# A change to a kernel

A Trainium2 kernel in Tile for eight cores. Each change is traced through the code before it is run; then its result is given, and at the end why.

## The inputs

From the reference program:

~~~python
kernel_name = 'mk_macaron_d1_jaxref_r8_874bb7'
~~~

The reference program's inputs, by name, type and shape, before any split over the cores:

~~~text
L0_attn_x: bfloat16 [4, 512, 128]
L0_attn_attn_W: bfloat16 [128, 256]
L0_attn_attn_b: bfloat16 [256]
L0_attn_freq_W: bfloat16 [256, 64]
L0_attn_freq_b: bfloat16 [64]
L0_attn_out_W: bfloat16 [128, 128]
L0_attn_out_b: bfloat16 [128]
L0_attn_proj_W: bfloat16 [128, 128]
L0_attn_proj_b: bfloat16 [128]
L0_attn_identity: bfloat16 [128]
L0_ffn_norm_weight: bfloat16 [128]
L0_ffn_router_w: bfloat16 [8, 128]
L0_ffn_router_b: bfloat16 [8]
L0_ffn_fc1_w: bfloat16 [8, 512, 128]
L0_ffn_fc1_b: bfloat16 [8, 512]
L0_ffn_fc2_w: bfloat16 [8, 128, 512]
L0_ffn_fc2_b: bfloat16 [8, 128]
~~~

## The kernel

This version passes the check below. Lines that stand in the diff are not repeated here, as marked.

~~~python
# ... lines 1 to 3 stand in the diff
F32 = mybir.dt.float32
BF = mybir.dt.bfloat16
F16 = mybir.dt.float16
I32 = mybir.dt.int32
I16 = mybir.dt.int16
ALU = mybir.AluOpType
ACT = mybir.ActivationFunctionType
AX = mybir.AxisListType
ALL = [list(range(8))]
PASSES = 4
NT1 = 33.0
TURN = 65536.0
SCALE = TURN / (2.0 * math.pi)
MAGIC = 12582912.0
def input_shard_spec():
    e8 = ("core_a", "core_b", "hbm")
    return {
        "L0_attn_x": (("core_a", "core_b"), None, None),
        "L0_ffn_fc1_w": (e8, None, None),
        "L0_ffn_fc1_b": (e8, None),
        "L0_ffn_fc2_w": (e8, None, None),
        "L0_ffn_fc2_b": (e8, None),
    }
def kernel(tc, ins, outs):
# ... lines 28 to 37 stand in the diff
        def bcast(dst, src, pattern, stream, kind="repeat"):
            with tc.collective(replica_groups=ALL, shared_outs=[dst], sems=1, stream=stream) as cc:
                (recv,) = cc.sems
                inc = cc.remote_dma_broadcast_einops(dst, src, remote_sem=recv, **{kind: pattern})
                cc.wait_inc(recv, inc, acquire=[dst])
        def col(ap):
            return ap.rearrange("(p o) -> p o", o=1)
# ... lines 45 to 79 stand in the diff
        nc.sync.dma_start(out=bv[:], in_=ins["L0_attn_attn_b"][128:256].partition_broadcast(128))
        obr = T("obr", [128, 128], BF)
        nc.sync.dma_start(out=obr[:], in_=ins["L0_attn_out_b"][:].partition_broadcast(128))
        pw = T("pw", [128, 128], BF)
        nc.sync.dma_start(out=pw[:], in_=ins["L0_attn_proj_W"][:, :])
        pbr = T("pbr", [128, 128], BF)
        nc.sync.dma_start(out=pbr[:], in_=ins["L0_attn_proj_b"][:].partition_broadcast(128))
        idb = T("idb", [128, 128], BF)
        G_.memset(idb[:], 0.0)
        G_.affine_select(out=idb[:], in_=idb[:], compare_op=ALU.not_equal, fill=1.0,
                         base=0, pattern=[[-1, 128]], channel_multiplier=1)
        xid32 = T("xid32", [128, 129], F32)
        G_.memset(xid32[:], 0.0)
        G_.affine_select(out=xid32[:], in_=xid32[:], compare_op=ALU.not_equal, fill=1.0,
                         base=1, pattern=[[-1, 129]], channel_multiplier=1)
        id32 = xid32[:, 1:129]
        eps10 = T("eps10", [128, 1])
        V.memset(eps10[:], 1e-10)
        eps5 = T("eps5", [128, 1])
        V.memset(eps5[:], 1e-5)
# ... lines 100 to 105 stand in the diff
        class Banks:
            def __init__(self, name):
                self.pool = tc.psum_pool(name=name, bufs=1, reuse_waits="tile")
                self.ps = self.pool.__enter__()
            def r(self):
                return self.ps.tile([128, 512], F32, name="r", bufs=2)
            def tr(self, n=128):
                return self.r()[:, 0:n // 2].bitcast(BF)
            def one(self, name):
                return self.ps.tile([128, 512], F32, name=name)
            def close(self):
                self.pool.__exit__(None, None, None)
        B = Banks("psm")
        wrT = T("wrT", [128, 8])
        nwf = T("nwf", [128, 1])
        x0b = T("x0b", [128, 2, 128], BF)
        V.tensor_copy(x0b[:], xa[:].rearrange("p (k r) c -> p k r c", r=2)[:, :, bass.ds(par, 1), :]
                      .rearrange("p k o c -> p k (o c)"))
        def stats(tag, xin, mul, eps):
            st = T("st" + tag, [128, 2, 6])
            mv = T("mv" + tag, [128, 2, 2])
            bs = T("bs" + tag, [128, 2])
            rs = T("rs" + tag, [128, 2])
            for t in range(2):
                V.bn_stats(out=st[:, t, :], in_=xin[t])
            for t in range(2):
                V.bn_aggr(out=mv[:, t, :], in_=st[:, t, :])
# ... lines 133 to 192 stand in the diff
        G_.tensor_copy(nwf[:], nw[:])
        G_.tensor_copy(f1bf[:], f1b[:])
        for k in range(4):
            pt = B.tr()
            P.transpose(pt, f1w[:, k, :], idb[:])
# ... lines 198 to 204 stand in the diff
        G_.affine_select(out=gs[:], in_=gs[:], compare_op=ALU.is_ge, fill=0.0, base=3,
# ... lines 206 to 235 stand in the diff
        G_.memset(s16[:], 0.0)
        for q in range(3):
# ... lines 238 to 244 stand in the diff
                V.tensor_tensor(out=pk[:, q + 1, :], in0=pk[:, q, :], in1=pb[:, 16 * q:16 * q + 16], op=ALU.subtract)
# ... lines 246 to 252 stand in the diff
                P.matmul(pz[:, c * 128:(c + 1) * 128], lhsT=sel[:, c, :], rhs=zT[:], start=True, stop=True)
# ... lines 254 to 259 stand in the diff
                    return T("%s%d" % (name, it) + tag, [128, 1], dt)
                cnt = tl("cnt", dt=F16)
                V.tensor_scalar(out=junk[:], in0=pz[:], scalar1=thr[:, 0:1], scalar2=None, op0=ALU.is_ge,
                                op1=ALU.add, accum_out=cnt[:])
# ... lines 264 to 276 stand in the diff
                else:
                    n = tl("n")
                    V.tensor_scalar(out=jk[:], in0=pc, scalar1=256.0, scalar2=None, op0=ALU.is_ge,
                                    op1=ALU.add, accum_out=n[:])
                    if it < PASSES - 1:
                        thr = tl("thr")
                        V.scalar_tensor_tensor(out=thr[:], in0=n[:], scalar=w33[:, 0:1], in1=base[:],
                                               op0=ALU.mult, op1=ALU.add)
                    V.scalar_tensor_tensor(out=nlo[:], in0=n[:], scalar=w33[:, 0:1], in1=lo[:],
                                           op0=ALU.mult, op1=ALU.add)
                    if it < PASSES - 1:
                        V.tensor_scalar(out=nw33[:], in0=w33[:], scalar1=1.0 / NT1, scalar2=None, op0=ALU.mult)
                lo, w33 = nlo, nw33
                if it < PASSES - 2:
                    wn, base = tl("wn"), tl("base")
                    V.tensor_scalar(out=wn[:], in0=jf[:], scalar1=1.0 / NT1, scalar2=None, op0=ALU.mult)
                    V.scalar_tensor_tensor(out=base[:], in0=wn[:], scalar=w33[:, 0:1], in1=lo[:],
                                           op0=ALU.mult, op1=ALU.add)
# ... lines 295 to 308 stand in the diff
        wqf = T("wqf", [128, 128], BF)
        wmf = T("wmf", [128, 128], BF)
        bqf = T("bqf", [128, 128])
        brz = T("brz", [128, 128], BF)
        bru = T("bru", [128, 128], BF)
        brp = T("brp", [128, 128], BF)
# ... lines 315 to 324 stand in the diff
            pt = B.tr()
            P.transpose(pt, src, idb[:])
            S.copy(dst[:], pt)
        for lhs, dst in ((awT, wqf), (owT, wmf)):
            pm = B.r()[:, 0:128]
            P.matmul(pm, lhsT=lhs[:], rhs=wf2, start=True, stop=True)
# ... lines 331 to 337 stand in the diff
        pm = B.r()[:, 0:128]
# ... lines 339 to 350 stand in the diff
        for h in range(2):
            V.tensor_scalar(out=acc[:, h * 64:(h + 1) * 64], in0=pm[:, 0:64], scalar1=em[:, 0:1], scalar2=SCALE,
                            op0=ALU.mult, op1=ALU.mult)
        V.scalar_tensor_tensor(out=acc[:], in0=hib[:], scalar=em[:, 2:3], in1=acc[:], op0=ALU.mult, op1=ALU.add)
        V.scalar_tensor_tensor(out=acc[:], in0=lob[:], scalar=em[:, 3:4], in1=acc[:], op0=ALU.mult, op1=ALU.add)
        mcol = T("mcol", [128, 1])
        V.tensor_scalar(out=mcol[:], in0=em[:, 1:2], scalar1=MAGIC, scalar2=None, op0=ALU.mult)
        V.tensor_scalar(out=idr[:], in0=acc[:], scalar1=mcol[:, 0:1], scalar2=None, op0=ALU.add)
        shm = T("shm", [128, 128], BF)
# ... lines 360 to 368 stand in the diff
                for k in range(4):
                    ph = B.ps.tile([128, 1024], F32, name="ph", bufs=2)
                    for hf in range(2):
                        P.matmul(ph[:, hf * 512:(hf + 1) * 512], lhsT=f1T[:, k, :],
                                 rhs=xall[t][:, hf * 4:(hf + 1) * 4, :], start=True, stop=True)
                    last = S.activation(out=hT[:, k, :], in_=ph[:], func=ACT.Gelu, bias=f1bf[:, k:k + 1])
                hTs.append(hT)
            yr = []
            for t in range(2):
                hT = hTs[t]
                ye = T("ye%d" % t + tag, [128, 8, 128], BF)
                pys = [B.r()[:].rearrange("p (r f) -> p r f", r=4) for g in range(2)]
                for g in range(2):
                    P.matmul(pys[g], lhsT=on1, rhs=f2z[:], start=True, stop=False)
                for k in range(4):
                    for g in range(2):
                        for i in range(4):
                            r = 4 * g + i
                            P.matmul(pys[g][:, i, :], lhsT=hT[:, k, r * 128:(r + 1) * 128], rhs=f2T[:, k, :],
                                     start=False, stop=(k == 3 and i == 3))
                if t == 0:
# ... lines 390 to 402 stand in the diff
            cb = T("cb" + tag, [128, 2, 8], BF)
            V.tensor_tensor(out=cb[:], in0=ms[:], in1=p[:].rearrange("p e t -> p t e"), op=ALU.mult)
            dg = T("dg" + tag, [128, 2, 2, 128, 4], BF)
            rg = T("rg" + tag, [128, 2])
# ... lines 407 to 473 stand in the diff
        xt2 = [T("xt2%d" % t, [128, 128]) for t in range(2)]
        nxt = [None, None]
        def const(step, t):
            pf = pse.tile([128, 128], F32, name="pf%d" % t, bufs=2)[:]
            if step == 0:
                w = win0[:] if t == 0 else win[:, 128:256]
            else:
                sh = (1 - t) if step == 1 else 1 << (step - 2)
                w = win[:, 128 - sh:256 - sh]
            P.matmul(pf, lhsT=idr[:], rhs=w, start=True, stop=False)
            nxt[t] = pf
        yT = T("yT", [128, 2, 128], BF)
        with tc.manual_schedule(engines={ET.PE, ET.Activation, ET.DVE}):
            for t in range(2):
                const(0, t)
            for step in range(9):
                newU, newD = [None, None], [None, None]
                for t in range(2):
                    pf = nxt[t]
                    if step == 0:
                        P.matmul(pf, lhsT=half(ub0, t), rhs=idb[:], start=False, stop=False)
                        P.matmul(pf, lhsT=half(uap, t), rhs=(shm if t == 0 else idb)[:], start=False, stop=True)
                    else:
                        src, sh = (1 - t, 1 - t) if step == 1 else (t, 1 << (step - 2))
                        P.matmul(pf, lhsT=half(U[t], 1), rhs=D[t][:], start=False, stop=False)
                        P.matmul(pf[:, sh:128], lhsT=half(U[src], 0), rhs=D[src][:, 0:128 - sh], start=False, stop=True)
                    zz = pse.tile([128, 128], F32, name="zz%d" % t)[:]
# ... lines 501 to 506 stand in the diff
                    P.matmul(zz, lhsT=s[:], rhs=ow[:], start=False, stop=True)
                    pzz[t] = zz
                    if step < 8:
                        P.matmul(uu, lhsT=s[:], rhs=wmf[:], start=False, stop=True)
                        const(step + 1, t)
                        us = sb.tile([128, 2, 2, 64], BF, name="us%d" % t, bufs=2)
                        S.copy(us[:], uu.rearrange("p (a f) -> p a f", a=2).unsqueeze(2).to_broadcast([128, 2, 2, 64]))
# ... lines 514 to 520 stand in the diff
                    V.tensor_scalar(out=me[:], in0=m[:], scalar1=1e-6, scalar2=None, op0=ALU.add)
                    r = sb.tile([128, 1], F32, name="r%d" % t, bufs=2)
                    V.reciprocal(out=r[:], in_=me[:])
                    R[t] = r
                    if step < 8:
                        d = sb.tile([128, 128], BF, name="d%d" % t, bufs=2)
                        V.tensor_scalar(out=d[:], in0=idb[:], scalar1=r[:, 0:1], scalar2=None, op0=ALU.mult)
                        newD[t] = d
                    else:
                        yy = T("yy%d" % t, [128, 128], BF)
                        V.scalar_tensor_tensor(out=yy[:], in0=zz, scalar=r[:, 0:1], in1=vv[:, t, :],
                                               op0=ALU.mult, op1=ALU.mult)
                        pzz[t] = yy
                U, D = newU, newD
# ... lines 535 to 565 stand in the diff
            every = T("every%d" % t, [128, 8, 128], BF)
            bcast(every[:], x3[:, t, :], "R p f -> S p R f", "o%d" % t)
            ev = every[:].rearrange("p (b r) c -> p b (r c)", r=2)
            for h in range(2):
                (nc.sync if h else nc.scalar).dma_start(out=ov[:, 2 * h:2 * h + 2, t, :], in_=ev[:, 2 * h:2 * h + 2])
~~~

## The check

Each version is built for the chip and then run in the instruction-level simulator with its race detector on. The run must end, and the outputs must be finite and agree with the reference within bounds. A version can fail by a data race, a semaphore race, a deadlock, NaN or inf, wrong values, a read of memory that it has not written, or a refusal by the build. The simulator fills memory that was never written with NaN and refuses most reads of bytes that still belong to an earlier tile. Tile gives a tile its slot at its first write; tiles of one tag take their slots in the order in which the code first writes them, while other ready work may be reordered; a deadlock over slots is found when the kernel is built. The race detector takes semaphore waits and drains, with what follows from them, as order. Queue order serves between TensorE's matmuls and transposes, except in the row-tile case below; on another engine it does not order a compute instruction's write after an earlier compute instruction's read, whatever the distance. It also counts as data races, when nothing orders them, two engines on one PSUM bank and 32-partition quadrant, reads included; two matmuls from different row tiles of one tiling mode into one bank and quadrant; and two Pool instructions in which different Q7 cores both read or both write the same 16 partitions, the cores being counted from each operand's start partition. A wait on an engine's compute instruction covers its earlier compute instructions. Most reads of SBUF or PSUM bytes last written under another tensor's name are refused, padding included.

## Change 1, to the kernel above

~~~diff
--- before.py
+++ after.py
@@ -1,3 +1,4 @@
+import contextlib
 import math
 import concourse.bass as bass
 from concourse import mybir
@@ -28,10 +29,12 @@
     nc = tc.nc
     x = ins["L0_attn_x"]
     V, S, G_, P = nc.vector, nc.scalar, nc.gpsimd, nc.tensor
+    ET = mybir.EngineType
+    LNEXP = "natural_log_exp_and_others"
+    S.preload_act_table_set(LNEXP)
     vpid = V.partition_id()
     par = V.snap(vpid % 2)
     pair = V.snap(vpid // 2)
-    LNEXP = "natural_log_exp_and_others"
     with tc.sbuf_pool(name="sb", bufs=1) as sb:
         def T(name, shape, dt=F32):
             return sb.tile(shape, dt, name=name)
@@ -45,35 +48,33 @@
         xa = T("xa", [128, 4, 128], BF)
         nc.sync.dma_start(out=xa[:], in_=x[0].rearrange("(p r) c -> p r c", r=4))
         wr8 = T("wr8", [8, 128], BF)
-        S.dma_start(out=wr8[:], in_=ins["L0_ffn_router_w"][:, :])
+        nc.sync.dma_start(out=wr8[:], in_=ins["L0_ffn_router_w"][:, :])
         nw8 = T("nw8", [8, 128], BF)
         nc.sync.dma_start(out=nw8[:], in_=ins["L0_ffn_norm_weight"][:].partition_broadcast(8))
         f1w = T("f1w", [128, 4, 128], BF)
-        S.dma_start(out=f1w[:], in_=ins["L0_ffn_fc1_w"][0].rearrange("(k p) h -> p k h", p=128))
+        S.dma_start(out=f1w[:], in_=ins["L0_ffn_fc1_w"][0].rearrange("(p k) h -> p k h", k=4))
         rb = T("rb", [128, 8], BF)
         nc.sync.dma_start(out=rb[:], in_=ins["L0_ffn_router_b"][:].partition_broadcast(128))
-        aw = T("aw", [128, 256], BF)
-        S.dma_start(out=aw[:], in_=ins["L0_attn_attn_W"][:, :])
         nw = T("nw", [128, 1], BF)
         nc.sync.dma_start(out=nw[:], in_=col(ins["L0_ffn_norm_weight"][:]))
-        ow = T("ow", [128, 128], BF)
-        S.dma_start(out=ow[:], in_=ins["L0_attn_out_W"][:, :])
+        f2w = T("f2w", [128, 512], BF)
+        S.dma_start(out=f2w[:], in_=ins["L0_ffn_fc2_w"][0])
+        aw = T("aw", [128, 256], BF)
+        nc.sync.dma_start(out=aw[:], in_=ins["L0_attn_attn_W"][:, :])
         f1b = T("f1b", [128, 4], BF)
-        nc.sync.dma_start(out=f1b[:], in_=ins["L0_ffn_fc1_b"][0].rearrange("(k p) -> p k", p=128))
-        S.preload_act_table_set(LNEXP)
+        nc.sync.dma_start(out=f1b[:], in_=ins["L0_ffn_fc1_b"][0].rearrange("(p k) -> p k", k=4))
         wf = T("wf", [128, 2, 64], BF)
         nc.sync.dma_start(out=wf[:], in_=ins["L0_attn_freq_W"][:, :].rearrange("(t c) f -> c t f", t=2))
-        f2w = T("f2w", [128, 4, 128], BF)
-        nc.sync.dma_start(out=f2w[:], in_=ins["L0_ffn_fc2_w"][0].rearrange("h (k f) -> h k f", k=4))
+        ow = T("ow", [128, 128], BF)
+        nc.sync.dma_start(out=ow[:], in_=ins["L0_attn_out_W"][:, :])
         bq = T("bq", [128, 1], BF)
         nc.sync.dma_start(out=bq[:], in_=col(ins["L0_attn_attn_b"][0:128]))
         obc = T("obc", [128, 1], BF)
         nc.sync.dma_start(out=obc[:], in_=col(ins["L0_attn_out_b"][:]))
         idc = T("idc", [128, 1], BF)
         nc.sync.dma_start(out=idc[:], in_=col(ins["L0_attn_identity"][:]))
-        fbr = T("fbr", [128, 128], BF)
-        nc.sync.dma_start(out=fbr[:, 0:64], in_=ins["L0_attn_freq_b"][:].partition_broadcast(128))
-        nc.sync.dma_start(out=fbr[:, 64:128], in_=ins["L0_attn_freq_b"][:].partition_broadcast(128))
+        fbr = T("fbr", [128, 64], BF)
+        nc.sync.dma_start(out=fbr[:], in_=ins["L0_attn_freq_b"][:].partition_broadcast(128))
         f2b = T("f2b", [128, 128], BF)
         nc.sync.dma_start(out=f2b[:], in_=ins["L0_ffn_fc2_b"][0].partition_broadcast(128))
         bv = T("bv", [128, 128], BF)
@@ -100,6 +101,28 @@
         ones = T("ones", [128, 260], BF)
         V.memset(ones[:], 1.0)
         on1 = ones[:, 0:128]
+        em = T("em", [128, 4])
+        V.memset(em[:], 0.0)
+        win = T("win", [128, 260], BF)
+        V.memset(win[:], 0.0)
+        for i in range(4):
+            V.memset(em[32 * i:32 * i + 1, i:i + 1], 1.0)
+            V.memset(win[32 * i:32 * i + 1, 0:(260 if i else 128)], 1.0)
+        i34 = T("i34", [128, 34])
+        V.memset(i34[:, 0:1], 0.0)
+        n = 1
+        while n < 34:
+            w = min(n, 34 - n)
+            V.tensor_scalar(out=i34[:, n:n + w], in0=i34[:, 0:w], scalar1=float(n), scalar2=None, op0=ALU.add)
+            n += w
+        q34 = T("q34", [128, 34])
+        V.tensor_scalar(out=q34[:], in0=i34[:], scalar1=-1.0, scalar2=32.0, op0=ALU.mult, op1=ALU.add)
+        r34 = T("r34", [128, 34])
+        V.tensor_scalar(out=r34[:], in0=q34[:], scalar1=21.0, scalar2=0.0, op0=ALU.subtract, op1=ALU.max)
+        V.scalar_tensor_tensor(out=r34[:], in0=r34[:], scalar=-0.7725, in1=r34[:], op0=ALU.mult, op1=ALU.mult)
+        V.scalar_tensor_tensor(out=q34[:], in0=q34[:], scalar=-0.25, in1=r34[:], op0=ALU.mult, op1=ALU.add)
+        e34 = T("e34", [128, 34])
+        S.activation(out=e34[:], in_=q34[:], func=ACT.Exp)
         wn8 = T("wn8", [8, 128])
         wsum = T("wsum", [8, 2])
         wc8 = T("wc8", [8, 128])
@@ -133,60 +156,86 @@
             S.activation(out=bs[:], in_=mv[:, :, 1], func=ACT.Ln, scale=mul, bias=eps[:, 0:1])
             S.activation(out=rs[:], in_=bs[:], func=ACT.Exp, scale=-0.5)
             return mv, rs
-        def front(tag, xin, mv, rs, xt, lbank, tbank):
+        def front(tag, xin, mv, rs, xt, lbank, tbank, early):
             pk = T("pk" + tag, [128, 4, 16])
-            G_.memset(pk[:, 3, :], 0.0)
+            V.memset(pk[:, 3, :], 0.0)
             src = lbank[:, 0:16].rearrange("p (t e) -> p t e", t=2)
-            for t in range(2):
-                P.matmul(src[:, t, :], lhsT=xt[t], rhs=wrT[:], start=True, stop=True)
+            xn = T("xn" + tag, [128, 2, 128], BF)
+            xall = [T("xall%d" % t + tag, [128, 8, 128], BF) for t in range(2)]
+            xTb = [T("xTb%d" % t + tag, [128, 128], BF) for t in range(2)]
+            pxn = [None, None]
+            def norm(t):
+                V.tensor_scalar(out=xn[:, t, :], in0=xin[t], scalar1=mv[:, t, 0:1],
+                                scalar2=rs[:, t:t + 1], op0=ALU.subtract, op1=ALU.mult)
+            def turn(t):
+                pxn[t] = tbank(t)
+                return P.transpose(pxn[t], xn[:, t, :], idb[:])
+            def send(t):
+                V.tensor_copy(xTb[t][:], pxn[t])
+                bcast(xall[t][:], xTb[t][:], "R p f -> S p R f", "x%d" % t)
+            def logits():
+                for t in range(2):
+                    l = P.matmul(src[:, t, :], lhsT=xt[t], rhs=wrT[:], start=True, stop=True)
+                return l
             lg = T("lg" + tag, [128, 2, 8])
+            nmx = T("nmx" + tag, [128, 2])
+            ex = T("ex" + tag, [128, 2, 8])
+            sm = T("sm" + tag, [128, 2])
+            rsm = T("rsm" + tag, [128, 2])
+            p = T("p" + tag, [128, 8, 2])
+            if early:
+                norm(0)
+                norm(1)
+                turn(0)
+                turn(1)
+                V.tensor_copy(wrT[:], pr)
+                send(0)
+                send(1)
+                lastp = logits()
+            else:
+                logits()
             for t in range(2):
                 V.scalar_tensor_tensor(out=lg[:, t, :], in0=src[:, t, :], scalar=rs[:, t:t + 1], in1=rb[:],
                                        op0=ALU.mult, op1=ALU.add)
-            nmx = T("nmx" + tag, [128, 2])
             V.tensor_reduce(out=nmx[:], in_=lg[:], axis=AX.X, op=ALU.max, negate=True)
-            ex = T("ex" + tag, [128, 2, 8])
-            for t in range(2):
-                S.activation(out=ex[:, t, :], in_=lg[:, t, :], func=ACT.Exp, bias=nmx[:, t:t + 1])
-            sm = T("sm" + tag, [128, 2])
+            if not early:
+                norm(0)
+                norm(1)
+                turn(0)
+                lastp = turn(1)
+            for t in range(2):
+                laste = S.activation(out=ex[:, t, :], in_=lg[:, t, :], func=ACT.Exp, bias=nmx[:, t:t + 1])
             V.tensor_reduce(out=sm[:], in_=ex[:], axis=AX.X, op=ALU.add)
-            rsm = T("rsm" + tag, [128, 2])
+            if not early:
+                send(0)
             V.reciprocal(out=rsm[:], in_=sm[:])
-            p = T("p" + tag, [128, 8, 2])
-            V.tensor_tensor(out=p[:].rearrange("p e t -> p t e"), in0=ex[:],
-                            in1=rsm[:].unsqueeze(2).to_broadcast([128, 2, 8]), op=ALU.mult)
+            lastv = V.tensor_tensor(out=p[:].rearrange("p e t -> p t e"), in0=ex[:],
+                                    in1=rsm[:].unsqueeze(2).to_broadcast([128, 2, 8]), op=ALU.mult)
             bcast(pk[:, 0, :].rearrange("p (r t) -> p r t", t=2), p[:], "R p S t -> S p R t", "z", "rearrange")
-            xn = T("xn" + tag, [128, 2, 128], BF)
-            for t in range(2):
-                V.tensor_scalar(out=xn[:, t, :], in0=xin[t], scalar1=mv[:, t, 0:1],
-                                scalar2=rs[:, t:t + 1], op0=ALU.subtract, op1=ALU.mult)
-            xall = []
-            for t in range(2):
-                pxn = tbank(t)
-                P.transpose(pxn, xn[:, t, :], idb[:])
-                xTb = T("xTb%d" % t + tag, [128, 128], BF)
-                V.tensor_copy(xTb[:], pxn)
-                xl = T("xall%d" % t + tag, [128, 8, 128], BF)
-                bcast(xl[:], xTb[:], "R p f -> S p R f", "x%d" % t)
-                xall.append(xl)
-            return p, pk, xall, ex
+            if not early:
+                send(1)
+            return p, pk, xall, ex, (lastv, laste, lastp)
         x0s = [x0b[:, t, :] for t in range(2)]
         xtA = T("xtA", [128, 256])
-        pxt = B.tr(256)
-        for t in range(2):
-            P.transpose(pxt[:, t * 128:(t + 1) * 128], x0s[t], idb[:])
-        S.copy(xtA[:], pxt)
-        mvA, rsA = stats("fA", x0s, 1.0 + 1e-5, eps10)
-        V.scalar_tensor_tensor(out=wn8[:], in0=wr8[:], scalar=1.0, in1=nw8[:], op0=ALU.mult, op1=ALU.mult,
-                               accum_out=wsum[:, 0:1])
-        V.tensor_scalar(out=wsum[:, 1:2], in0=wsum[:, 0:1], scalar1=1.0 / 128, scalar2=None, op0=ALU.mult)
-        V.tensor_scalar(out=wc8[:], in0=wn8[:], scalar1=wsum[:, 1:2], scalar2=None, op0=ALU.subtract)
-        pr = B.r()[:, 0:8]
-        P.transpose(pr, wc8[:], xid32[0:8, 1:9])
-        V.tensor_copy(wrT[:], pr)
-        pA, pkA, xallA, exA = front("A", x0s, mvA, rsA, [xtA[:, 0:128], xtA[:, 128:256]], B.r(), lambda t: B.tr())
+        with tc.manual_schedule(engines={ET.DVE, ET.PE, ET.Activation}):
+            pxt = B.tr(256)
+            for t in range(2):
+                P.transpose(pxt[:, t * 128:(t + 1) * 128], x0s[t], idb[:])
+            S.copy(xtA[:], pxt)
+            mvA, rsA = stats("fA", x0s, 1.0 + 1e-5, eps10)
+            V.scalar_tensor_tensor(out=wn8[:], in0=wr8[:], scalar=1.0, in1=nw8[:], op0=ALU.mult, op1=ALU.mult,
+                                   accum_out=wsum[:, 0:1])
+            V.tensor_scalar(out=wsum[:, 1:2], in0=wsum[:, 0:1], scalar1=1.0 / 128, scalar2=None, op0=ALU.mult)
+            V.tensor_scalar(out=wc8[:], in0=wn8[:], scalar1=wsum[:, 1:2], scalar2=None, op0=ALU.subtract)
+            pr = B.one("pz")[:, 0:8]
+            P.transpose(pr, wc8[:], xid32[0:8, 1:9])
+            pA, pkA, xallA, exA, lastsA = front("A", x0s, mvA, rsA, [xtA[:, 0:128], xtA[:, 128:256]], B.one("pc"),
+                                                lambda t: B.tr(), True)
+        after = contextlib.ExitStack()
+        for l in lastsA:
+            after.enter_context(tc.issue_after(l.ins))
         xfA = T("xfA", [128, 2, 128])
-        G_.tensor_copy(xfA[:], x0b[:])
+        V.tensor_copy(xfA[:], x0b[:])
         f1T = T("f1T", [128, 4, 128], BF)
         f2T = T("f2T", [128, 4, 128], BF)
         f1bf = T("f1bf", [128, 4])
@@ -198,7 +247,7 @@
             S.activation(out=f1T[:, k, :], in_=pt, func=ACT.Copy, scale=nwf[:, 0:1])
         for k in range(4):
             pt = B.tr()
-            P.transpose(pt, f2w[:, k, :], idb[:])
+            P.transpose(pt, f2w[:].rearrange("p (f k) -> p f k", k=4)[:, :, k], idb[:])
             V.tensor_copy(f2T[:, k, :], pt)
         gs = T("gs", [128, 32], F16)
         G_.memset(gs[:], 1.0)
@@ -206,30 +255,17 @@
                          pattern=[[4, 32]], channel_multiplier=-1)
         G_.affine_select(out=gs[:], in_=gs[:], compare_op=ALU.is_ge, fill=0.0, base=0,
                          pattern=[[-4, 32]], channel_multiplier=1)
-        i34 = T("i34", [128, 34], I32)
-        G_.iota(i34[:], pattern=[[1, 34]], base=0, channel_multiplier=0)
-        q34 = T("q34", [128, 34])
-        V.tensor_scalar(out=q34[:], in0=i34[:], scalar1=-1.0, scalar2=32.0, op0=ALU.mult, op1=ALU.add)
-        r34 = T("r34", [128, 34])
-        V.tensor_scalar(out=r34[:], in0=q34[:], scalar1=21.0, scalar2=0.0, op0=ALU.subtract, op1=ALU.max)
-        V.tensor_tensor(out=r34[:], in0=r34[:], in1=r34[:], op=ALU.mult)
-        V.tensor_scalar(out=r34[:], in0=r34[:], scalar1=-0.7725, scalar2=None, op0=ALU.mult)
-        V.scalar_tensor_tensor(out=q34[:], in0=q34[:], scalar=-0.25, in1=r34[:], op0=ALU.mult, op1=ALU.add)
-        e34 = T("e34", [128, 34])
-        S.activation(out=e34[:], in_=q34[:], func=ACT.Exp)
         d33 = T("d33", [128, 33])
         V.tensor_tensor(out=d33[:], in0=e34[:, 1:34], in1=e34[:, 0:33], op=ALU.subtract)
         dw = T("dw", [128, 32])
         V.tensor_tensor(out=dw[:], in0=d33[:, 1:33], in1=d33[:, 0:32], op=ALU.subtract)
-        V.tensor_scalar(out=dw[:], in0=dw[:], scalar1=1.001, scalar2=None, op0=ALU.mult)
+        V.tensor_scalar(out=dw[:], in0=dw[:], scalar1=1.001 / NT1, scalar2=None, op0=ALU.mult)
         jk = T("jk", [128, 34])
         tab0 = T("tab0", [128, 1])
         V.scalar_tensor_tensor(out=jk[:, 0:32], in0=gs[:], scalar=1.0, in1=e34[:, 1:33], op0=ALU.mult, op1=ALU.mult,
                                accum_out=tab0[:])
         jf = T("jf", [128, 1])
-        i33 = T("i33", [128, 34])
-        V.tensor_copy(i33[:], i34[:])
-        V.scalar_tensor_tensor(out=jk[:, 0:32], in0=gs[:], scalar=1.0, in1=i33[:, 1:33], op0=ALU.mult, op1=ALU.mult,
+        V.scalar_tensor_tensor(out=jk[:, 0:32], in0=gs[:], scalar=1.0, in1=i34[:, 1:33], op0=ALU.mult, op1=ALU.mult,
                                accum_out=jf[:])
         sel = T("sel", [128, 4, 128], BF)
         s16 = T("s16", [128, 4, 4], BF)
@@ -238,7 +274,7 @@
             G_.affine_select(out=s16[:], in_=s16[:], compare_op=ALU.not_equal, fill=1.0, base=-16 * q,
                              pattern=[[-1, 4], [-4, 4]], channel_multiplier=1)
         for c in range(4):
-            S.copy(sel[:, c, :].rearrange("p (j s) -> p j s", s=4), s16[:, c, :].unsqueeze(1).to_broadcast([128, 32, 4]))
+            V.tensor_copy(sel[:, c, :].rearrange("p (j s) -> p j s", s=4), s16[:, c, :].unsqueeze(1).to_broadcast([128, 32, 4]))
         def search(tag, pk):
             pb = pk[:].rearrange("p q i -> p (q i)").bitcast(BF).rearrange("p (n two) -> p n two", two=2)[:, :, 1]
             for q in range(2):
@@ -246,7 +282,7 @@
             pt = B.tr()[0:64]
             P.transpose(pt, pb, idb[:])
             zT = T("zT" + tag, [128, 128], BF)
-            G_.memset(zT[:], 0.0)
+            V.memset(zT[:], 0.0)
             V.tensor_copy(zT[0:64, :], pt)
             pz = B.one("pz")
             for c in range(4):
@@ -254,6 +290,7 @@
             pc = B.one("pc")[:, 0:32]
             junk = T("junk" + tag, [128, 512], BF)
             jk = T("jk" + tag, [128, 32])
+            jk2 = T("jk2" + tag, [128, 32])
             thr, lo, w33, base = tab0, None, None, None
             for it in range(PASSES):
                 def tl(name, dt=F32):
@@ -264,13 +301,10 @@
                 P.matmul(pc, lhsT=cnt[:].to_broadcast([128, 128]), rhs=gs[:], start=True, stop=True)
                 nw33, nlo = tl("w33"), tl("lo")
                 if it == 0:
-                    wd = tl("wd")
                     V.scalar_tensor_tensor(out=jk[:], in0=pc, scalar=256.0, in1=dw[:],
-                                           op0=ALU.is_ge, op1=ALU.mult, accum_out=wd[:])
-                    V.scalar_tensor_tensor(out=jk[:], in0=pc, scalar=256.0, in1=d33[:, 0:32],
+                                           op0=ALU.is_ge, op1=ALU.mult, accum_out=nw33[:])
+                    V.scalar_tensor_tensor(out=jk2[:], in0=pc, scalar=256.0, in1=d33[:, 0:32],
                                            op0=ALU.is_ge, op1=ALU.mult, accum_out=nlo[:])
-                    V.tensor_scalar(out=nw33[:], in0=wd[:], scalar1=1.2e-37, scalar2=1.0 / NT1,
-                                    op0=ALU.add, op1=ALU.mult)
                     thr = tl("thr")
                     V.scalar_tensor_tensor(out=thr[:], in0=jf[:], scalar=nw33[:, 0:1], in1=nlo[:],
                                            op0=ALU.mult, op1=ALU.add)
@@ -295,14 +329,6 @@
             thall = T("thall" + tag, [128, 8])
             bcast(thall[:].unsqueeze(2), lo[:], "R p f -> S p R f", "t")
             return thall
-        em = T("em", [128, 4])
-        V.tensor_copy(em[:], idb[:].rearrange("p (i k) -> p i k", k=32)[:, :, 0])
-        mo = T("mo", [128, 2])
-        V.tensor_reduce(out=mo[:, 0:1], in_=em[:, 1:4], axis=AX.X, op=ALU.add)
-        V.tensor_reduce(out=mo[:, 1:2], in_=em[:], axis=AX.X, op=ALU.add)
-        win = T("win", [128, 260], BF)
-        V.tensor_scalar(out=win[:, 128:260], in0=ones[:, 128:260], scalar1=mo[:, 0:1], scalar2=None, op0=ALU.mult)
-        V.tensor_scalar(out=win[:, 0:128], in0=on1, scalar1=mo[:, 1:2], scalar2=None, op0=ALU.mult)
         xid = T("xid", [128, 130], BF)
         V.memset(xid[:], 0.0)
         V.tensor_copy(xid[:, 1:129], idb[:])
@@ -315,10 +341,10 @@
         idr = T("idr", [128, 128], BF)
         awT = T("awT", [128, 128], BF)
         owT = T("owT", [128, 128], BF)
-        G_.tensor_scalar(out=brz[:], in0=obr[:], scalar1=em[:, 0:1], scalar2=None, op0=ALU.mult)
-        G_.tensor_scalar(out=brp[:], in0=pbr[:], scalar1=em[:, 0:1], scalar2=None, op0=ALU.mult)
+        V.tensor_scalar(out=brz[:], in0=obr[:], scalar1=em[:, 0:1], scalar2=None, op0=ALU.mult)
+        V.tensor_scalar(out=brp[:], in0=pbr[:], scalar1=em[:, 0:1], scalar2=None, op0=ALU.mult)
         f2z = T("f2z", [128, 4, 128], BF)
-        G_.tensor_scalar(out=f2z[:], in0=f2b[:].unsqueeze(1).to_broadcast([128, 4, 128]), scalar1=em[:, 0:1],
+        V.tensor_scalar(out=f2z[:], in0=f2b[:].unsqueeze(1).to_broadcast([128, 4, 128]), scalar1=em[:, 0:1],
                          scalar2=None, op0=ALU.mult)
         wf2 = wf[:].rearrange("c t f -> c (t f)")
         for src, dst in ((aw[:, 0:128], awT), (ow[:], owT)):
@@ -331,7 +357,7 @@
             S.mul(dst[:], pm, SCALE)
         rep = T("rep", [128, 3, 128], BF)
         for i, src in enumerate((bq, obc, idc)):
-            G_.tensor_copy(rep[:, i, :], src[:].to_broadcast([128, 128]))
+            V.tensor_copy(rep[:, i, :], src[:].to_broadcast([128, 128]))
         pm = B.r()[:, 0:128]
         P.matmul(pm, lhsT=rep[:, 0, :], rhs=wf2, start=True, stop=True)
         S.mul(bqf[:], pm, SCALE)
@@ -339,12 +365,12 @@
         P.matmul(pm, lhsT=rep[:, 1, :], rhs=wf2, start=True, stop=True)
         V.tensor_scalar(out=bru[:], in0=pm, scalar1=em[:, 0:1], scalar2=SCALE, op0=ALU.mult, op1=ALU.mult)
         tot = T("tot", [128, 128])
-        G_.tensor_scalar(out=tot[:], in0=fbr[:], scalar1=SCALE, scalar2=None, op0=ALU.mult)
-        G_.tensor_scalar(out=tot[:, 64:128], in0=tot[:, 64:128], scalar1=TURN / 4, scalar2=None, op0=ALU.add)
+        V.tensor_scalar(out=tot[:, 0:64], in0=fbr[:], scalar1=SCALE, scalar2=None, op0=ALU.mult)
+        V.tensor_scalar(out=tot[:, 64:128], in0=fbr[:], scalar1=SCALE, scalar2=TURN / 4, op0=ALU.mult, op1=ALU.add)
         hib = T("hib", [128, 128], BF)
-        G_.tensor_copy(hib[:], tot[:])
+        V.tensor_copy(hib[:], tot[:])
         lob = T("lob", [128, 128])
-        G_.tensor_tensor(out=lob[:], in0=tot[:], in1=hib[:], op=ALU.subtract)
+        V.tensor_tensor(out=lob[:], in0=tot[:], in1=hib[:], op=ALU.subtract)
         acc = T("acc", [128, 128])
         pm = B.r()[:, 0:128]
         P.matmul(pm[:, 0:64], lhsT=rep[:, 2, :], rhs=wf[:, 0, :], start=True, stop=True)
@@ -360,9 +386,10 @@
         V.tensor_copy(shm[:], xid[:, bass.ds(par, 128)])
         win0 = T("win0", [128, 128], BF)
         V.tensor_copy(win0[:], win[:, bass.ds(127 + par, 128)])
+        after.close()
         thallA = search("A", pkA)
         i8 = T("i8", [128, 128, 4], BF)
-        def experts(tag, xall):
+        def experts(tag, xall, p, thall):
             hTs = []
             for t in range(2):
                 hT = T("hT%d" % t + tag, [128, 4, 1024], BF)
@@ -390,13 +417,15 @@
                     for g in range(4):
                         V.tensor_copy(ye[:, 2 * g:2 * g + 2, :], pys[g // 2][:, 2 * (g % 2):2 * (g % 2) + 2, :])
                 else:
-                    V.tensor_copy(ye[:, 0:4, :], pys[0])
+                    with tc.manual_schedule(engines={ET.DVE}):
+                        dg, rg = gates(tag, p, thall)
+                        V.tensor_copy(ye[:, 0:4, :], pys[0])
                     S.copy(ye[:, 4:8, :], pys[1])
                 y = T("yr%d" % t + tag, [128, 8, 128], BF)
                 bcast(y[:], ye[:], "R p S f -> S p R f", "y%d" % t, "rearrange")
                 yr.append(y)
-            return yr, last
-        def combine(tag, p, thall, yr, xin, xout):
+            return yr, dg, rg, last
+        def gates(tag, p, thall):
             ms = T("ms" + tag, [128, 2, 8])
             V.tensor_tensor(out=ms[:], in0=p[:].rearrange("p e t -> p t e"),
                             in1=thall[:].unsqueeze(1).to_broadcast([128, 2, 8]), op=ALU.is_ge)
@@ -407,67 +436,77 @@
             gsum = T("gsum" + tag, [128, 2])
             g2 = T("g2" + tag, [128, 2])
             for t in range(2):
-                po = B.r()[:, 0:128]
                 for h in range(2):
                     V.tensor_tensor(out=dg[:, t, h], in0=i8[:], in1=cb[:, t, 4 * h:4 * h + 4].unsqueeze(1).to_broadcast([128, 128, 4]),
                                     op=ALU.mult)
-                if t == 0:
-                    V.tensor_reduce(out=gsum[:], in_=cb[:], axis=AX.X, op=ALU.add)
-                    V.tensor_scalar(out=g2[:], in0=gsum[:], scalar1=1e-9, scalar2=2.0, op0=ALU.max, op1=ALU.mult)
-                    V.reciprocal(out=rg[:], in_=g2[:])
+            V.tensor_reduce(out=gsum[:], in_=cb[:], axis=AX.X, op=ALU.add)
+            V.tensor_scalar(out=g2[:], in0=gsum[:], scalar1=1e-9, scalar2=2.0, op0=ALU.max, op1=ALU.mult)
+            V.reciprocal(out=rg[:], in_=g2[:])
+            return dg, rg
+        def combine(dg, rg, yr, xin, xout):
+            for t in range(2):
+                po = B.r()[:, 0:128]
                 for e in range(8):
                     P.matmul(po, lhsT=dg[:, t, e // 4, :, e % 4], rhs=yr[t][:, e, :], start=(e == 0), stop=(e == 7))
                 V.scalar_tensor_tensor(out=xout[:, t, :], in0=po, scalar=rg[:, t:t + 1], in1=xin[t],
                                        op0=ALU.mult, op1=ALU.add)
         gdum = T("gdum", [128, 1])
         S.activation(out=gdum[:], in_=exA[:, 1, 0:1], func=ACT.Gelu)
-        yrA, lastA = experts("A", xallA)
-        G_.tensor_copy(i8[:], idb[:].unsqueeze(2).to_broadcast([128, 128, 4]))
+        yrA, dgA, rgA, lastA = experts("A", xallA, pA, thallA)
+        V.tensor_copy(i8[:], idb[:].unsqueeze(2).to_broadcast([128, 128, 4]))
         with tc.issue_after(lastA.ins):
             S.preload_act_table_set(LNEXP)
         x1 = T("x1", [128, 2, 128])
-        combine("A", pA, thallA, yrA, [xfA[:, 0, :], xfA[:, 1, :]], x1)
-        x1s = [x1[:, t, :] for t in range(2)]
-        mv, rs = stats("a", x1s, 1.0, eps5)
-        sdum = T("sdum", [128, 1])
-        S.activation(out=sdum[:], in_=rs[:, 0:1], func=ACT.Sin, scale=1e-6)
         h1 = T("h1", [128, 2, 128], BF)
-        for t in range(2):
-            V.tensor_scalar(out=h1[:, t, :], in0=x1[:, t, :], scalar1=mv[:, t, 0:1], scalar2=None, op0=ALU.subtract)
         h1T = T("h1T", [128, 256], BF)
         ua0 = T("ua0", [128, 2, 64], BF)
         ub0 = T("ub0", [128, 2, 2, 64], BF)
         uall = T("uall", [128, 8, 128], BF)
         vv = T("vv", [128, 2, 128])
-        ph1 = B.tr(256)
-        for t in range(2):
-            P.transpose(ph1[:, t * 128:(t + 1) * 128], h1[:, t, :], idb[:])
-        V.tensor_copy(h1T[:], ph1)
-        puv = B.r()[:, 0:256].rearrange("p (t f) -> p t f", t=2)
-        for t in range(2):
-            P.matmul(puv[:, t, :], lhsT=h1T[:, t * 128:(t + 1) * 128], rhs=wqf[:], start=True, stop=True)
-        for t in range(2):
-            V.scalar_tensor_tensor(out=ua0[:, t, :], in0=puv[:, t, 0:64], scalar=rs[:, t:t + 1], in1=bqf[:, 0:64],
-                                   op0=ALU.mult, op1=ALU.add)
-        bcast(uall[:], ua0[:].rearrange("p t f -> p (t f)"), "R p f -> S p R f", "u")
-        for t in range(2):
-            V.scalar_tensor_tensor(out=ub0[:, t], in0=puv[:, t, 64:128].unsqueeze(1).to_broadcast([128, 2, 64]),
-                                   scalar=rs[:, t:t + 1], in1=bqf[:, 64:128].unsqueeze(1).to_broadcast([128, 2, 64]),
-                                   op0=ALU.mult, op1=ALU.add)
-        pv = B.one("pz")
-        for t in range(2):
-            P.matmul(pv[:, t * 128:(t + 1) * 128], lhsT=h1T[:, t * 128:(t + 1) * 128], rhs=aw[:, 128:256], start=True, stop=True)
-        for t in range(2):
-            V.scalar_tensor_tensor(out=vv[:, t, :], in0=pv[:, t * 128:(t + 1) * 128], scalar=rs[:, t:t + 1], in1=bv[:],
-                                   op0=ALU.mult, op1=ALU.add)
+        with tc.manual_schedule(engines={ET.PE, ET.DVE}):
+            combine(dgA, rgA, yrA, [xfA[:, 0, :], xfA[:, 1, :]], x1)
+            mv, rs = stats("a", [x1[:, t, :] for t in range(2)], 1.0, eps5)
+            for t in range(2):
+                V.tensor_scalar(out=h1[:, t, :], in0=x1[:, t, :], scalar1=mv[:, t, 0:1], scalar2=None, op0=ALU.subtract)
+            ph1 = B.tr(256)
+            for t in range(2):
+                P.transpose(ph1[:, t * 128:(t + 1) * 128], h1[:, t, :], idb[:])
+            V.tensor_copy(h1T[:], ph1)
+            puv = B.r()[:, 0:256].rearrange("p (t f) -> p t f", t=2)
+            for t in range(2):
+                P.matmul(puv[:, t, :], lhsT=h1T[:, t * 128:(t + 1) * 128], rhs=wqf[:], start=True, stop=True)
+            pv = B.one("pz")
+            for t in range(2):
+                P.matmul(pv[:, t * 128:(t + 1) * 128], lhsT=h1T[:, t * 128:(t + 1) * 128], rhs=aw[:, 128:256], start=True, stop=True)
+            for t in range(2):
+                V.scalar_tensor_tensor(out=ua0[:, t, :], in0=puv[:, t, 0:64], scalar=rs[:, t:t + 1], in1=bqf[:, 0:64],
+                                       op0=ALU.mult, op1=ALU.add)
+            bcast(uall[:], ua0[:].rearrange("p t f -> p (t f)"), "R p f -> S p R f", "u")
+            for t in range(2):
+                V.scalar_tensor_tensor(out=ub0[:, t], in0=puv[:, t, 64:128].unsqueeze(1).to_broadcast([128, 2, 64]),
+                                       scalar=rs[:, t:t + 1], in1=bqf[:, 64:128].unsqueeze(1).to_broadcast([128, 2, 64]),
+                                       op0=ALU.mult, op1=ALU.add)
+            for t in range(2):
+                V.scalar_tensor_tensor(out=vv[:, t, :], in0=pv[:, t * 128:(t + 1) * 128], scalar=rs[:, t:t + 1], in1=bv[:],
+                                       op0=ALU.mult, op1=ALU.add)
+        sdum = T("sdum", [128, 1])
+        S.activation(out=sdum[:], in_=rs[:, 0:1], func=ACT.Sin, scale=1e-6)
         B.close()
+        xd = T("xd", [128, 2, 128])
+        xl = T("xl", [128, 2, 128])
+        def upper(a, t):
+            return a[:, t, :].bitcast(BF).rearrange("p (n two) -> p n two", two=2)[:, :, 1]
+        if True:
+            for t in range(2):
+                G_.tensor_tensor(out=xd[:, t, :], in0=x1[:, t, :], in1=upper(x1, t), op=ALU.subtract)
+            for t in range(2):
+                G_.tensor_tensor(out=xl[:, t, :], in0=xd[:, t, :], in1=upper(xd, t), op=ALU.subtract)
         uap = T("uap", [128, 2, 2, 64], BF)
         upr = uall[:].rearrange("p (b r) (t f) -> p b (r t) f", r=2, t=2)
         V.tensor_copy(uap[:, 0], upr[:, bass.ds(pair, 1), bass.ds(3 - 3 * par, 1), :].rearrange("p a b f -> p (a b) f").to_broadcast([128, 2, 64]))
         V.tensor_copy(uap[:, 1], upr[:, bass.ds(pair, 1), bass.ds(2 - par, 1), :].rearrange("p a b f -> p (a b) f").to_broadcast([128, 2, 64]))
         def half(u, a):
             return u[:, a].rearrange("p d f -> p (d f)")
-        ET = mybir.EngineType
         pse_pool = tc.psum_pool(name="pse", bufs=1, reuse_waits="tile")
         pse = pse_pool.__enter__()
         U, D, R, pzz, ppx, ppt = ([None, None] for _ in range(6))
@@ -501,6 +540,9 @@
                     P.matmul(zz, lhsT=on1, rhs=brz[:], start=True, stop=False)
                     uu = pse.tile([128, 128], F32, name="uu%d" % t)[:]
                     P.matmul(uu, lhsT=on1, rhs=(bru if step < 8 else brp)[:], start=True, stop=False)
+                    if step == 8:
+                        for a in (x1, xd, xl):
+                            P.matmul(uu, lhsT=idb[:], rhs=upper(a, t), start=False, stop=False)
                     s = sb.tile([128, 128], BF, name="s%d" % t, bufs=2)
                     low = pf.bitcast(I16).rearrange("p (n two) -> p n two", two=2)[:, :, 0]
                     lsin = S.activation(out=s[:], in_=low, func=ACT.Sin, scale=2.0 * math.pi / TURN * (1.0 - 2e-7))
@@ -514,7 +556,6 @@
                         newU[t] = us
                     else:
                         ppx[t] = uu
-                        P.matmul(uu, lhsT=id32, rhs=x1[:, t, :], start=False, stop=False)
                     m = sb.tile([128, 1], F32, name="m%d" % t, bufs=2)
                     V.tensor_reduce(out=m[:], in_=zz, axis=AX.X, op=ALU.max, apply_absolute_value=True)
                     me = sb.tile([128, 1], F32, name="me%d" % t, bufs=2)
@@ -535,31 +576,35 @@
             S.preload_act_table_set(LNEXP)
             pyt = [None, None]
             for t in range(2):
-                pyt[t] = pse.tile([128, 128], F32, name="pf%d" % t, bufs=2)[:, 0:64].bitcast(BF)
                 ppt[t] = pse.tile([128, 128], F32, name="pf%d" % t, bufs=2)[:]
                 P.matmul(ppt[t], lhsT=brp[:], rhs=on1, start=True, stop=False)
-                P.matmul(ppt[t], lhsT=x1[:, t, :], rhs=id32, start=False, stop=False)
+                for a in (x1, xd, xl):
+                    P.matmul(ppt[t], lhsT=upper(a, t), rhs=idb[:], start=False, stop=False)
+                pyt[t] = pse.tile([128, 128], F32, name="pf%d" % t, bufs=2)[:, 0:64].bitcast(BF)
                 P.transpose(pyt[t], pzz[t][:], idb[:])
+            for t in range(2):
                 S.copy(yT[:, t, :], pyt[t])
                 P.matmul(ppx[t], lhsT=yT[:, t, :], rhs=pw[:], start=False, stop=True)
                 P.matmul(ppt[t], lhsT=pw[:], rhs=yT[:, t, :], start=False, stop=True)
             for t in range(2):
                 S.copy(xt2[t][:], ppt[t])
-        mvB, rsB = stats("fB", ppx, 1.0 + 1e-5, eps10)
-        pB, pkB, xallB, exB = front("B", ppx, mvB, rsB, [xt2[0][:], xt2[1][:]],
-                                    pse.tile([128, 128], F32, name="zz0"),
-                                    lambda t: pse.tile([128, 128], F32, name="pf%d" % t, bufs=2)[:, 0:64].bitcast(BF))
+            mvB, rsB = stats("fB", ppx, 1.0 + 1e-5, eps10)
+            pB, pkB, xallB, exB, lastsB = front("B", ppx, mvB, rsB, [xt2[0][:], xt2[1][:]],
+                                                pse.tile([128, 128], F32, name="zz0"),
+                                                lambda t: pse.tile([128, 128], F32, name="pf%d" % t, bufs=2)[:, 0:64].bitcast(BF),
+                                                False)
         x2 = T("x2", [128, 2, 128])
-        for t in range(2):
-            S.copy(x2[:, t, :], ppx[t])
+        with tc.issue_after(lastsB[1].ins):
+            for t in range(2):
+                S.copy(x2[:, t, :], ppx[t])
         gdum2 = T("gdum2", [128, 1])
         S.activation(out=gdum2[:], in_=exB[:, 1, 0:1], func=ACT.Gelu)
         pse_pool.__exit__(None, None, None)
         B = Banks("psn")
         thallB = search("B", pkB)
-        yrB, _ = experts("B", xallB)
+        yrB, dgB, rgB, _ = experts("B", xallB, pB, thallB)
         x3 = T("x3", [128, 2, 128], BF)
-        combine("B", pB, thallB, yrB, [x2[:, 0, :], x2[:, 1, :]], x3)
+        combine(dgB, rgB, yrB, [x2[:, 0, :], x2[:, 1, :]], x3)
         B.close()
         ov = outs[0].rearrange("b (p k r) c -> p b k (r c)", k=2, r=2)
         for t in range(2):
~~~

### Trace

1. Hunks in order.
 - Header and lines 28-37: `contextlib` import, `ET` and `LNEXP` move up, the table preload moves first.
 - Loads: queue changes; `f1w` and `f1b` take hidden index `(p k)`; `f2w` becomes [128, 512]; `fbr` shrinks to [128, 64].
 - Constants: `em`, `win`, `i34`, `q34`, `r34`, `e34` are made early on DVE.
 - `front`: gains `early`, reorders normalise, transpose, send and logits, and returns the last instructions; `pr` and logits go to tags `pz` and `pc`; the call is under `manual_schedule`; then `issue_after` holds a region open to `after.close()`.
 - `search`: `wd` goes, `jk2` comes, `dw` is divided by 33.
 - Pool work moves to DVE (`brz`, `f2z`, `rep`, `tot`, `hib`, `lob`).
 - `experts`/`combine`: the gate part becomes `gates`, called inside `experts` at t=1; `combine` keeps the matmuls.
 - Middle: `x1` to `vv` under a manual schedule, `xd` and `xl` added on Pool.
 - Tail: the residual goes in as three bf16 matmuls; `pyt` is allocated after `ppt`; `front` B goes inside the manual schedule.

2. Hidden-index layout. Does the new layout pair fc1 with fc2? `f1w` row p, slice k is hidden 4p+k. `f1b` by `(p k) -> p k` is also 4p+k. For `f2w`, `rearrange("p (f k) -> p f k", k=4)[:, :, k]` takes column 4f+k, and the transpose puts f on partitions, so `f2T[:, k, :]` partition f is hidden 4f+k. For k=0, p=5 all three give 20; for k=3, p=127 all give 511. The layouts agree.

3. Early constants. `em[32*i, i]` is 1, which is what the removed copy of `idb` columns 0, 32, 64, 96 gave. `win` has row 0 set over 0:128 and rows 32, 64, 96 over 0:260. The old form used `mo[:,1]` (all four) for 0:128 and `mo[:,0]` (three) for 128:260. These are equal. The starts 0, 32, 64, 96 are quadrant starts.
 `i34`: n=1 writes column 1 from 0; n=2 writes 2:4; then 4:8, 8:16, 16:32, and n=32 has w=2, writing 32:34. All 34 columns are written, each from columns already written. `r34` is now -0.7725·r·r, added to -0.25·q: the same value.

4. `dw` and `nw33`. The factor 1.001/33 moves into `dw`, and accumulating gives wd/33. The dropped 1.2e-37 term only matters for a zero width. `jk2` is written as an output only. `fbr` [128, 64] feeds both halves of `tot`, and the second half adds `TURN / 4` after the scale: the same numbers as before.

5. `front` A and PSUM. `B.tr(256)` and two `B.tr()` use tag `r` with two slots; `pxt` is read by `S.copy(xtA)` before the second of the new pair needs its slot. `pr` is in `pz`, the logits in `pc`. `wrT` is written from `pr` in `early` before `logits()` reads it. On PE the order is pxt, pr, turn 0, turn 1, logits; on DVE it is stats, wn8 to wc8, norm 0, norm 1, wrT, send. Turn needs norm, logits need wrT and xtA, and none of these points back. No cycle.
 The psm pool has `r` 2 banks, `pz` 1, `pc` 1, `ph` 2x2 banks: 8 in all, as the Trainium skill's PSUM page allows.

6. The `issue_after` region. The edges come from the last DVE, ACT and PE instructions of `front` A. The instructions held include `xfA`, `f1T`, `f2T` and `sel`. Does any of `front` A's work need one of these? It reads `x0b`, `idb`, `rb`, `rs`, `mvA`, `xtA` and `pr`, all made before, and `wrT`, which it writes itself. No cycle from this place.

7. `gates` inside `experts`. At t=1 the code runs `dg, rg = gates(tag, p, thall)`. `gates` writes `ms`, then `cb`, and then
 `V.tensor_tensor(out=dg[:, t, h], in0=i8[:], in1=cb[:, t, 4 * h:4 * h + 4]...`.
 Who writes `i8` before that? Its allocation is `i8 = T("i8", [128, 128, 4], BF)`, after `thallA = search("A", pkA)`. That call writes nothing, and a tile has no slot until its first write.
 The writer is `V.tensor_copy(i8[:], idb[:].unsqueeze(2).to_broadcast([128, 128, 4]))`. It stands after `yrA, dgA, rgA, lastA = experts("A", xallA, pA, thallA)`.

8. Could the old code have had the same order? In the old code the gate products were in `combine("A", ...)`, called after the copy into `i8`, so the write came first. Moving the gate part into `experts` moved the four reads ahead of that line; the copy itself stayed put and only changed engine.

9. Could scheduling still save it? Tile builds dependencies from the order in which instructions are traced. At trace time the four products of A (t=0,1; h=0,1) meet an `i8` with no writer, so they get no read-after-write edge. The later copy gets a write-after-read edge on them, so it is held behind the reads. The reads also sit inside `manual_schedule(engines={ET.DVE})`, which the copy follows. On every schedule the products of A read 128 x 512 bf16 elements of `i8` unwritten. No other line names `i8`, and all parts of `experts` and `gates` are printed. For B the copy has been made, so only A is affected.

10. What would follow in values: `dg` would take NaN from memory never written, and from there `po`, `x1` and the rest. The check names the read itself as a failure, and a tile without a slot or writer is met before any output is compared.

11. Remaining places.
 - `upper` takes the high half of each fp32 word; `xd` = x1 - upper(x1), `xl` = xd - upper(xd). Three 8-bit pieces cover the 24-bit significand, and each is written before the step-8 matmuls read it. Both Pool operands are in SBUF.
 - Tail `pf%d` with two slots: `ppt[t]`, then `pyt[t]`. The `front` B `tbank(t)` tile comes third and needs one free slot; `S.copy(yT[:, t, :], pyt[t])` and `S.copy(xt2[t][:], ppt[t])` free one each without needing `tbank`. No cycle.
 - `experts` t=1: both `r` slots are held by `pys` while `gates` runs on DVE, and `gates` takes no PSUM, so the evacuation follows.
 - `combine` takes `r` slots after these copies free them.

12. Weighing. The layouts, the constants, the bank counts and the tail order close. The reads of `i8` in `gates("A")` before its only write are certain on every schedule, and no earlier fault was found. The forecast is a read of memory that was never written. NaN on the way is the next most likely form in which the same fault could be reported, with a build refusal behind it.

Verdict before the run: it reads memory that it has not written, or goes out of bounds (chance of passing: 3 in 100).

### Result

The version read memory that it had not written, or went out of bounds.

~~~text
concourse.bass_interp.WorkerFailure: Worker process crashed during simulation: 1 (exit code 1), 4 (exit code 1), 7 (exit code 1)
Worker 1 raised RuntimeError: Attempt to read data for sbuf tensor i8_454 (id: 117) accessed memory that's uninitialized
(The other workers' errors are in this exception's `raised`, and on stderr.)
~~~

## Trying a fix

Trace step 7 found this fault. The tensor `i8_454` is the tile `i8`; the message's "uninitialized" read is by the `dg` products in `gates("A")`, traced before the only copy into `i8`. The repair traces that copy ahead of `experts("A", ...)`, which gives the products their writer.

~~~diff
--- before.py
+++ after.py
@@ -453,6 +453,6 @@
         gdum = T("gdum", [128, 1])
         S.activation(out=gdum[:], in_=exA[:, 1, 0:1], func=ACT.Gelu)
+        V.tensor_copy(i8[:], idb[:].unsqueeze(2).to_broadcast([128, 128, 4]))
         yrA, dgA, rgA, lastA = experts("A", xallA, pA, thallA)
-        V.tensor_copy(i8[:], idb[:].unsqueeze(2).to_broadcast([128, 128, 4]))
         with tc.issue_after(lastA.ins):
             S.preload_act_table_set(LNEXP)
~~~

With the copy traced first, the four products of A wait for it, and those of B find the same finished tile. The copy reads only `idb`, which is made early, so it adds no cycle with the manually scheduled DVE part; no tile or bank is added. The remaining risk is a second fault in the reordered middle or tail that the unwritten read hid. The slot orders there close, so a pass is likely. Chance of passing: 88 in 100.

The patched version passed the check.

The pass confirms that tracing the copy before `experts("A", ...)` suffices; the patched version was not run on a chip. It cures the fault: the products of A gain a real writer through an ordinary dependency, and the change is kept whole. Directly after `i8 = T("i8", [128, 128, 4], BF)` would serve as well.

## Why change 1 failed

Tile takes dependencies from traced order, and a tile's allocation writes nothing, so a read needs its writer on a line traced earlier. Before the change the products were traced in `combine("A", ...)`, which stood after the `G_.tensor_copy` into `i8`; that order alone protected them.

A chip would be harmed: by the code, `dg` for block A would be built from whatever bytes lie in `i8` instead of the repeated identity, and the expert sums would be wrong unless those bytes happened to hold it.

The trace in hindsight. The forecast was right. Step 7 decided it and step 9 closed the way out through scheduling. The result settles the doubt in steps 10 and 12 over NaN: the read itself was refused. The pass of the patched version agrees with steps 5 and 11, which found the bank count and the slot orders sound: no second fault lay behind the first. Step 1 is false in one item: `e34` is made early by `S.activation`, on ScalarE and not on DVE; nothing in the forecast turned on it.

To carry over. When a block of reads moves from one helper into another that is called earlier, find the writer of each tile the block reads and check that it is still traced ahead of the read in the first call, whether it stands before the call or inside it.
